# A change to a kernel

A Trainium2 kernel in raw Bass. Each change is traced through the code before it is run; then its result is given, and at the end why.

## The inputs

From the reference program:

~~~python
kernel_name = 'mk_adaln_d1_jaxref_r4_5ee368'
~~~

The reference program's inputs, by name, type and shape:

~~~text
L0_attn_x: float32 [4, 512, 512]
L0_attn_wq: float32 [512, 3072]
L0_attn_wkv_a: float32 [512, 192]
L0_attn_wkv_b: float32 [128, 4096]
L0_attn_wo: float32 [2048, 512]
L0_ffn_wa: float32 [512, 16]
L0_ffn_rg: float32 [16, 512, 256]
L0_ffn_rgb: float32 [16, 256]
L0_ffn_rw1: float32 [16, 512, 256]
L0_ffn_rb1: float32 [16, 256]
L0_ffn_rw2: float32 [16, 256, 512]
L0_ffn_rb2: float32 [16, 512]
L0_ffn_sg: float32 [2, 512, 256]
L0_ffn_sgb: float32 [2, 256]
L0_ffn_sw1: float32 [2, 512, 256]
L0_ffn_sb1: float32 [2, 256]
L0_ffn_sw2: float32 [2, 256, 512]
L0_ffn_sb2: float32 [2, 512]
L0_c: float32 [4, 512]
L0_wmod: float32 [512, 3072]
~~~

## The kernel

This version passes the check below. Parts that the changes do not touch are left out, as marked.

~~~python
from contextlib import ExitStack
import numpy as np
import concourse.bass as bass
from concourse import mybir
ALU = mybir.AluOpType
ACT = mybir.ActivationFunctionType
AX = mybir.AxisListType
F32 = mybir.dt.float32
F32R = mybir.dt.float32r
BF16 = mybir.dt.bfloat16
I32 = mybir.dt.int32
U32 = mybir.dt.uint32
B, S, D = 4, 512, 512
H, NOPE, ROPE, VD, LORA = 16, 128, 64, 128, 128
E, SH, F = 16, 2, 256
P = 128
DC = D // P
FC = F // P
TB = S // P
NT = B * TB
# ... lines 21 to 27 left out
NBLK = (B * S * TOP - E) // PB + E
NE = E + SH
VECS = 6
class Chain:
    def __init__(self, eng, sem, base=0):
        self.eng, self.sem, self.base, self.n = eng, sem, base, 0
    def after(self, ins):
        ins.then_inc(self.sem, 1)
        self.wait()
    def wait(self):
        self.n += 1
        self.eng.wait_ge(self.sem, self.base + self.n)
class Kernel:
    def __init__(self, nc, ctx, ins, out):
        self.nc, self.ctx, self.out = nc, ctx, out
        self.ins = ins
        self.sems = []
        d = lambda name, shape, dt: nc.dram_tensor(name, shape, dt, kind="Internal").ap()
        self.mod_d = d("mod_d", [B, VECS * D], F32)
        self.wqk_d = d("wqk_d", [H, P, 2, DC, P], F32)
        self.hT_d = d("hT_d", [B, P, DC, 2, S], F32)
        self.cT_d = d("cT_d", [B, P, 2, S], F32)
        self.kpe_d = d("kpe_d", [B, P, 2, S], F32)
        self.c_d = d("c_d", [B, P, TB, 2, P], F32)
        self.qpe_d = d("qpe_d", [B, H * HALF // P, P, P // HALF, S], F32)
# ... lines 53 to 57 left out
        self.h2_d = d("h2_d", [B * S, D], F32)
        self.h2T_d = d("h2T_d", [P, DC, 2, S], F32)
        self.y_d = d("y_d", [NBLK * PB, D], F32)
        self.ident = self.sb("ident", [P, P], F32)
    def sb(self, name, shape, dt, ctx=None):
        return (ctx or self.ctx).enter_context(self.nc.sbuf_tensor(name, shape, dt))
    def ps(self, name, shape, dt, ctx):
        return ctx.enter_context(self.nc.psum_tensor(name, shape, dt))
    def sem(self, name):
        self.sems.append(self.nc.alloc_semaphore(name=name))
        return self.sems[-1]
# ... lines 69 to 73 left out
def split3(nc, out, pairs):
    last = None
    for n, (sh, sl, mh, ml) in enumerate(pairs):
        nc.tensor.matmul(out, sh, mh, start=n == 0, stop=False)
        nc.tensor.matmul(out, sh, ml, start=False, stop=False)
        last = nc.tensor.matmul(out, sl, mh, start=False, stop=n == len(pairs) - 1)
    return last
class Front:
    def __init__(self, K, ctx):
        sb = lambda n, s, d: K.sb(n, s, d, ctx)
        self.x0 = sb("f_x0", [P, TB, D], F32)
        self.mask = sb("f_mask", [P, S], BF16)
        self.st = sb("f_st", [P, TB, 6], F32)
        self.mv = sb("f_mv", [P, TB, 2], F32)
# ... lines 88 to 93 stand in the diff
    def stats(self, nc, dve, b, x, seen):
        ch = Chain(dve, self.dch, b * (2 * TB))
# ... lines 96 to 106 left out
    def norm(self, nc, dve, b, x):
        dve.wait_ge(self.rstd_ok, b + 1)
        for t in range(TB):
            m = nc.vector.tensor_scalar(x[:, t], x[:, t], self.mv[:, t, 0:1], self.rs[:, t:t + 1], ALU.subtract, ALU.mult)
# ... lines 111 to 114 left out
class Batch:
    def __init__(self, K, ctx, hT):
        self.hT = hT
        self.cT = K.sb("a_cT", [P, 2, 2, S], F32R, ctx)
        self.kpe = K.sb("a_kpe", [P, 2, 2, S], F32R, ctx)
        self.cv = K.sb("a_cv", [P, TB, 2, P], F32R, ctx)
        self.wqk = K.sb("a_wqk", [P, 2, 2, DC, P], F32R, ctx)
        self.qpe = K.sb("a_qpe", [P, 2, S], F32R, ctx)
# ... lines 123 to 128 left out
        self.K = K
# ... lines 130 to 135 left out
    def raw(self, sp, b, e, q, shared):
        g_, w_, d_ = ("sg", "sw1", "sw2") if shared else ("rg", "rw1", "rw2")
        one = bass.ds(e, 1)
        row = slice(q * P, (q + 1) * P)
        f_, o = slice(q // 2 * P, (q // 2 + 1) * P), q % 2 * (D // 2)
        ins = self.K.ins
        for n, src in enumerate((ins["L0_ffn_" + g_][one, row, :], ins["L0_ffn_" + w_][one, row, :],
                                 ins["L0_ffn_" + d_][one, f_, o:o + D // 2])):
            sp.dma_start(self.rw[:, b, n * F:(n + 1) * F], src.rearrange("a p f -> (a p) f")).then_inc(self.raw_in[b], 16)
    def stored(self, eng):
        for u in range(2):
            eng.wait_ge(self.out_h[u], 16 * (B // 2 + 1 - u))
            eng.wait_ge(self.out_q[u], 16 * (B * TB // 2 + 1))
            eng.wait_ge(self.out_s[u], 32 * (H // 2))
        eng.wait_ge(self.out_k, 16 * (P // HALF + 1) * B)
        eng.wait_ge(self.out_c, 16 * B)
class Weights:
    def __init__(self, K, ctx):
        sb = lambda n, s, d: K.sb(n, s, d, ctx)
        self.spare = sb("w_spare", [P, DC, 2, S], F32)
# ... lines 156 to 160 left out
        self.wqT = sb("w_wqT", [P, D], F32)
        self.kvT = sb("w_kvT", [P, KVD], F32)
# ... lines 163 to 169 stand in the diff
    NC = LORA + ROPE
    GH = P // HALF
    NG = H // GH
    KST = 16 * (GH + 1)
    FEW = B - 1
    assert NG == TB == DC == 4 and ROPE + ROPE == P and 1 + FEW * (NG + 1) == H
# ... lines 176 to 182 stand in the diff
        wpe = sb("p_wpe", [P, DC, 2, NG, 2, P], F32R)
        wc = sb("p_wc", [P, DC, 2, 2 * P], F32R)
        mc = sb("p_mc", [P, 2, 2, DC], F32)
        hT = [sb("p_hT", [P, DC, 2, S], F32R), A.hT[:, 0]]
        ck_ = sb("p_ck", [P, 2, 2, S], F32R)
        cr_ = sb("p_cr", [P, TB, 2, P], F32R)
        qs = sb("p_qs", [P, 2, 4, S], F32R)
        xs = [X.x0, N.x]
# ... lines 191 to 198 left out
        ck = lambda b, n: A.cT[:, 0] if b == FEW and n == 0 else ck_[:, n]
        cr = lambda b: cr_ if b < FEW else A.cv
        wcst = N.h[:, :, :].rearrange("p a n -> p (a n)")[:, 0:DC * NC].rearrange("p (c n) -> p c n", c=DC)
        wst = qs[:, :, :, :].bitcast(F32).rearrange("p a b n -> p (a b n)").rearrange("p (c n) -> p c n", c=DC)
        px = K.ps("p_px", [P, 2, S], F32, ctx)
        pc = K.ps("p_pc", [P, 2, S], F32, ctx)
        pq = K.ps("p_pq", [P, 2, 2, S], F32, ctx)
        pw, pm = pq[:, 1, 0], pq[:, 1, 1]
        pr = pc[0:B, 1]
        w_in, wc_in, t_in, w_hi, w_lo = (K.sem("p_w_in"), K.sem("p_wc_in"), X.t_in, K.sem("p_w_hi"), K.sem("p_w_lo"))
        x_n, x_t, mc_ok = X.x_n, K.sem("p_x_t"), K.sem("p_mc_ok")
# ... lines 210 to 214 left out
        out_h, out_q, out_k, out_c = A.out_h, A.out_q, A.out_k, A.out_c
        const_in, c_in, silu, cs_t, cs_ok = (K.sem("w_const_in"), K.sem("w_c_in"), K.sem("w_silu"), K.sem("w_cs_t"),
                                             K.sem("w_cs_ok"))
        wm_in = [K.sem("w_wm_in0"), K.sem("w_wm_in1")]
        row_mm, row_ok, col_t, col_ok = K.sem("w_row_mm"), K.sem("w_row_ok"), K.sem("w_col_t"), K.sem("w_col_ok")
        mask_in, mask_z, k_in = K.sem("w_mask_in"), K.sem("w_mask_z"), K.sem("p_k_in")
        mod_mm, mod_ev, mod_ok, dch = K.sem("w_mod_mm"), K.sem("w_mod_ev"), K.sem("w_mod_ok"), K.sem("w_dch")
        mod_out = [K.sem("w_mod_out0"), K.sem("w_mod_out1")]
        in_s, out_s = [K.sem("w_in0"), K.sem("w_in1")], A.out_s
        tr, ev, mm, s_hi, s_lo = K.sem("w_tr"), K.sem("w_ev"), K.sem("w_mm"), K.sem("w_hi"), K.sem("w_lo")
        def store_q(sp, b, g):
# ... lines 226 to 232 stand in the diff
                u = h % 2
                sp.dma_start(W.wq[:, u], K.ins["L0_attn_wq"].rearrange("(c p) n -> p c n", p=P)[
                    :, :, h * QD:h * QD + NOPE]).then_inc(in_s[u], 16)
                sp.dma_start(W.wkv[:, u], K.ins["L0_attn_wkv_b"][:, h * KVD:(h + 1) * KVD]).then_inc(in_s[u], 16)
                sp.dma_start(W.wo[:, u], K.ins["L0_attn_wo"][h * VD:(h + 1) * VD, :]).then_inc(in_s[u], 16)
            def load_mod(v):
                sp.dma_start(W.wm[:, v % 2], K.ins["L0_wmod"].rearrange("(c p) (v n) -> v p c n", p=P, n=D)[v]
                             ).then_inc(wm_in[v % 2], 16)
            def head(h):
# ... lines 242 to 246 left out
                sp.dma_start(K.wqk_d[h:h + 1].rearrange("a p s c n -> p (a s) (c n)"),
                             W.hl[:, u].bitcast(F32)).then_inc(out_s[u], 16)
                sp.dma_start(K.mhl_d[h // 2, :, u], W.ml[:, u].bitcast(F32)).then_inc(out_s[u], 16)
# ... lines 250 to 266 left out
            def store_mod(v):
                sp.wait_ge(mod_ok, v - 1)
                sp.dma_start(K.mod_d[:, v * D:(v + 1) * D], W.mrow[:, v % 2]).then_inc(mod_out[v % 2], 16)
            sp.dma_start(K.ident[:, :], K.ins["c_const"][0]).then_inc(const_in, 16)
            sp.dma_start(cs, K.ins["L0_c"]).then_inc(c_in, 16)
            load_x(0)
            load_mod(0)
            sp.dma_start(wcst[:, :, :], K.ins["L0_attn_wkv_a"].rearrange("(c p) n -> p c n", p=P)).then_inc(wc_in, 16)
            load_mod(1)
            load(0)
            wqv = K.ins["L0_attn_wq"].rearrange("(c p) (h q) -> p c h q", p=P, q=QD)
            for c in range(DC):
                sp.dma_start(wst[:, c].rearrange("p (h q) -> p h q", q=ROPE), wqv[:, c, :, NOPE:QD]).then_inc(w_in, 16)
            sp.dma_start(maskf, K.ins["c_const"][1]).then_inc(mask_in, 16)
            load_x(1)
            load(1)
            sp.dma_start(N.rows[:, :, :], K.ins["c_rope"].rearrange("a p n -> p a n")).then_inc(t_in, 16)
            sp.wait_ge(row_mm, 2)
            load_mod(2)
            load_mod(3)
            head(0)
            for b in range(FEW):
# ... lines 289 to 295 left out
                for g in range(NG):
# ... lines 297 to 299 left out
                        store_k(b)
                    elif g == 2:
# ... lines 302 to 312 stand in the diff
                sp.wait_ge(out_s[u], 32 * (H // 2))
                sp.wait_ge(mod_out[u], 16 * (len(MODS) // 2))
            for i in range(2):
# ... lines 316 to 321 stand in the diff
            store_q(sp, b, 0)
            sp.wait_ge(out_q[0], 16 * (b * NG // 2 + 2))
            for i in range(2):
                A.load_q(sp, i, i)
# ... lines 326 to 329 left out
        def gpsimd(pool):
# ... lines 331 to 338 left out
            nc.gpsimd.memset(X.half[:, :], -0.5).then_inc(X.pch, 1)
            pool.wait_ge(X.pch, 1)
            X.rstd(nc, pool, 0)
            nc.gpsimd.memset(X.mask[:, 0:S - P], 0.0).then_inc(mask_z, 1)
            pool.wait_ge(mask_in, 16)
            nc.gpsimd.tensor_copy(X.mask[:, S - P:S], maskf).then_inc(mask_z, 1)
            X.rstd(nc, pool, 1)
            for b in range(B):
                for g in range(NG):
                    add(b, g)
                    if g == NG - 1 and b + 2 < B:
                        X.rstd(nc, pool, b + 2)
                    q_low(b, g)
            pool.wait_ge(q_lo, B * NG)
        def scalar(act):
# ... lines 354 to 365 left out
            def take(h):
                act.wait_ge(tr, h + 1)
                nc.scalar.activation(W.wqT[:, :], pw, ACT.Copy).then_inc(ev, 1)
                nc.scalar.activation(W.kvT[:, :], pm[:, 0:KVD], ACT.Copy).then_inc(ev, 1)
            def high(h):
# ... lines 371 to 374 left out
                nc.scalar.activation(W.hl[:, u, 0], pw, ACT.Copy).then_inc(s_hi, 1)
                nc.scalar.activation(W.ml[:, u, 0], pm, ACT.Copy).then_inc(s_hi, 1)
# ... lines 377 to 439 left out
        def vector(dve):
            ch = Chain(dve, dch)
            def columns(b):
                nc.vector.tensor_copy(mc[:, b % 2], modcol[:, batch(b)]).then_inc(mc_ok, 1)
            def stats(b):
                X.stats(nc, dve, b, xs[b % 2], (b % 2, b // 2 * 16 + 16))
            def norm(b):
                X.norm(nc, dve, b, xs[b % 2])
                columns(b)
            def h_whole_low(b, c):
                v = b % 2
                dve.wait_ge(h_hi, b * DC + c + 1)
                nc.vector.tensor_scalar(hf[:, c % 2], px[:, c % 2], mc[:, v, 1, c:c + 1], mc[:, v, 0, c:c + 1],
                                        ALU.mult, ALU.add).then_inc(h_full, 1)
                dve.wait_ge(h_full, b * DC + c + 1)
                nc.vector.tensor_tensor(hT[v][:, c, 1], hf[:, c % 2], hT[v][:, c, 0].bitcast(F32), ALU.subtract).then_inc(h_lo, 1)
            def low(h):
                u = h % 2
                dve.wait_ge(s_hi, 2 * h + 1)
                nc.vector.tensor_tensor(W.hl[:, u, 1], pw, W.hl[:, u, 0].bitcast(F32), ALU.subtract).then_inc(s_lo, 1)
                dve.wait_ge(s_hi, 2 * h + 2)
                nc.vector.tensor_tensor(W.ml[:, u, 1], pm, W.ml[:, u, 0].bitcast(F32), ALU.subtract).then_inc(s_lo, 1)
# ... lines 462 to 475 stand in the diff
                    ch.after(nc.vector.tensor_scalar(m, m, 0.25, None, ALU.max))
                    ch.after(nc.vector.tensor_tensor(m, m, W.msgn[:, :], ALU.mult))
                dve.sem_inc(mod_ok, 1)
# ... lines 479 to 481 left out
            def rope_key(b):
                dve.wait_ge(cp, b * 2 + 2)
                dve.wait_ge(rot, b * NG + 1)
                nc.vector.tensor_tensor(qc[:, 0, 0], pc[:, 1], tab[:, 2], ALU.mult)
                nc.vector.tensor_tensor(qc[ROPE:P, 1, 0], pc[0:ROPE, 1], tab[0:ROPE, 3], ALU.mult)
                nc.vector.tensor_tensor(qc[0:ROPE, 1, 0], pc[ROPE:P, 1], tab[ROPE:P, 3], ALU.mult).then_inc(k_rd, 1)
# ... lines 488 to 496 left out
            def rotate(b, g):
# ... lines 498 to 500 left out
                for k in range(2):
                    m = nc.vector.tensor_tensor(qc[:, k], src, tab[:, k:k + 1].broadcast_to([P, 2, S]), ALU.mult)
                m.then_inc(q_rd, 1)
            dve.sem_inc(q_rd, 2)
            for credit in (r_lo, k_rd, rot):
                dve.sem_inc(credit, 1)
# ... lines 507 to 513 stand in the diff
            nc.vector.tensor_copy(W.mrow[:, 0], pw[0:B]).then_inc(row_ok, 1)
            dve.wait_ge(w_hi, 5)
            nc.vector.tensor_tensor(wc[:, :, 1, 0:P], wcst[:, :, 0:LORA], wc[:, :, 0, 0:P].bitcast(F32), ALU.subtract).then_inc(w_lo, 1)
# ... lines 517 to 523 left out
            nc.vector.tensor_scalar(W.mrow[:, 1], pm[0:B], 1.0, None, ALU.add).then_inc(row_ok, 1)
# ... lines 525 to 540 left out
            for b in range(B):
# ... lines 542 to 546 left out
                for g in range(NG):
# ... lines 548 to 558 left out
                    if (b, g) in MODS:
                        mod_row(MODS[b, g])
# ... lines 561 to 563 left out
        def tensor(pe):
# ... lines 565 to 584 left out
            def transposes(h):
# ... lines 586 to 589 left out
                for c in range(DC):
                    nc.tensor.transpose(pw[:, c * P:(c + 1) * P], W.wq[:, u, c], K.ident[:, :])
                for n in range(2):
                    t = nc.tensor.transpose(pm[:, n * P:(n + 1) * P], W.wkv[:, u, n * P:(n + 1) * P], K.ident[:, :])
                t.then_inc(tr, 1)
            def products(h):
                pe.wait_ge(ev, 2 * h + 2)
                for c in range(DC):
                    nc.tensor.matmul(pw[:, c * P:(c + 1) * P], W.wqT[:, c * P:(c + 1) * P], W.kvT[:, 0:P], start=True, stop=True)
                nc.tensor.matmul(pm, W.kvT[:, P:2 * P], W.wo[:, h % 2], start=True, stop=True).then_inc(mm, 1)
            def mod(b, v):
                pe.wait_ge(k_rd, b + 2)
                if v > 2:
# ... lines 603 to 609 stand in the diff
                return product(pq[:, s, e], b, lambda c, w: wpe[:, c, w, g, e])
            pe.wait_ge(const_in, 16)
            pe.wait_ge(silu, 2)
            for c in range(DC):
                t = nc.tensor.transpose(pw[:, c * B:(c + 1) * B], csg[:, c * P:(c + 1) * P], K.ident[0:B, 0:B])
            t.then_inc(cs_t, 1)
            pe.wait_ge(cs_ok, 1)
# ... lines 617 to 623 stand in the diff
                    x_trans(0, 0)
                    x_trans(0, 1)
            pe.wait_ge(row_ok, 2)
            for v in range(2):
                for c in range(DC):
                    o = (v * DC + c) * B
                    t = nc.tensor.transpose(pc[:, 0, o:o + B], W.mrow[:, v, c * P:(c + 1) * P], K.ident[0:B, 0:B])
# ... lines 631 to 636 left out
            for b in range(FEW):
# ... lines 638 to 640 left out
                if b:
                    pe.wait_ge(mod_ev, min(2 * b, len(MODS)))
                latent(b, 1)
                products(head_l(b))
                for g in range(NG):
# ... lines 646 to 652 left out
                    if (b, g) in MODS:
                        mod(b, MODS[b, g])
# ... lines 655 to 672 left out
class SecondNorm:
    def __init__(self, K, ctx):
        self.K = K
        sb = lambda n, s, d: K.sb(n, s, d, ctx)
# ... lines 677 to 693 left out
    def prepare(self, pool):
        nc, ins = self.K.nc, self.K.ins["L0_ffn_sb2"]
        self.chain = Chain(pool, self.pch)
        self.cleared()
        self.chain.after(nc.gpsimd.memset(self.half[:, :], -0.5))
        for e in range(SH):
            pool.dma_start(self.t[:, e], ins[e:e + 1, :].broadcast_to([P, D])).then_inc(self.loaded, 16)
# ... lines 701 to 705 left out
    def load(self, pool, b):
        K = self.K
        pool.dma_start(self.x[:, :, :], K.ins["L0_attn_x"][b].rearrange("(t p) n -> p t n", p=P)).then_inc(self.loaded, 16)
        pool.dma_start(self.rows[:, :, :].rearrange("p v n -> p (v n)"),
                       K.mod_d[b:b + 1, 2 * D:6 * D].broadcast_to([P, 4 * D])).then_inc(self.loaded, 16)
    def steps(self, pool, b):
        K, nc, tt = self.K, self.K.nc, self.K.nc.gpsimd.tensor_tensor
        ch = self.chain
        x, t, h = self.x, self.t, self.h
        def tiles(out, a, b_, op, sem):
            for i in range(TB):
                ins = tt(out[:, i:i + 1], a[:, i:i + 1], b_(i), op)
                if sem is ch.sem:
                    ins.then_inc(sem, 1)
# ... lines 720 to 722 left out
            else:
                ins.then_inc(sem, 1)
        row = lambda v: lambda i: self.rows[:, v:v + 1].broadcast_to([P, 1, D])
        tile_of = lambda src: lambda i: src[:, i:i + 1]
        tiles(t, self.acc, row(0), ALU.mult, ch.sem)
# ... lines 728 to 731 left out
        for i in range(TB):
            nc.gpsimd.tensor_scalar(self.h[:, i], self.x[:, i], self.mv[:, i, 0:1], self.rs[:, i:i + 1],
                                    ALU.subtract, ALU.mult).then_inc(ch.sem, 1)
            ch.n += 1
        pool.wait_ge(ch.sem, ch.base + ch.n)
        tiles(h, h, row(2), ALU.mult, ch.sem)
        tiles(h, h, row(1), ALU.add, ch.sem)
        pool.dma_start(K.h2_d[b * S:(b + 1) * S].rearrange("(t p) n -> p t n", p=P), h[:, :, :]).then_inc(self.h2_out, 16)
        tiles(t, h, lambda i: self.b2[:, :].unsqueeze(1).broadcast_to([P, 1, D]), ALU.add, ch.sem)
        tiles(t, t, row(3), ALU.mult, ch.sem)
        tiles(x, x, tile_of(t), ALU.add, ch.sem)
    def last_share(self, dve, i):
        if i == 0:
            dve.wait_ge(self.loaded, 16 * SH + 32 * B)
        self.K.nc.vector.tensor_tensor(self.acc[:, i], self.acc[:, i], self.rows[:, 0], ALU.mult)
# ... lines 747 to 763 left out
    def last_scaled(self, dve, h):
        dve.wait_ge(self.rstd_ok, 1)
        for i in range(TB):
            self.K.nc.vector.tensor_scalar(h[:, i], self.x[:, i], self.mv[:, i, 0:1], self.rs[:, i:i + 1],
                                           ALU.subtract, ALU.mult).then_inc(self.dch, 1)
    def last_modulated(self, dve, h, v, op, n, done=None):
        for i in range(TB):
            dve.wait_ge(self.dch, n * TB + i + 1)
            ins = self.K.nc.vector.tensor_tensor(h[:, i], h[:, i], self.rows[:, v], op).then_inc(self.dch, 1)
# ... lines 773 to 775 left out
    def last_base(self, ch, h, gate, i):
        tt = self.K.nc.vector.tensor_tensor
        ch.after(tt(h[:, i], h[:, i], self.b2[:, :], ALU.add))
        ch.after(tt(h[:, i], h[:, i], gate[:, :], ALU.mult))
# ... lines 780 to 792 left out
def stage_attention(K, N, X, A, front, rotated, mask_z):
    nc = K.nc
    front_sync, front_gpsimd, front_scalar, front_vector, front_tensor, last_query, last_rows = front
# ... lines 796 to 798 left out
    CW = 2 * F + D // 2
    EXTRA = SH * DC
    with ExitStack() as ctx:
        sb = lambda n, s, d: K.sb(n, s, d, ctx)
# ... lines 803 to 816 stand in the diff
        psY = K.ps("a_psY", [P, 512], F32, ctx)
        psT = K.ps("a_psT", [P, 2, 512], F32, ctx)
        psS = K.ps("a_psS", [P, 3, 512], F32, ctx)
        psZ = K.ps("a_psZ", [P, 512], F32, ctx)
# ... lines 821 to 828 left out
        ot, ac = K.sem("a_ot"), K.sem("a_ac")
        mh_in = [K.sem("a_mh_in0"), K.sem("a_mh_in1")]
# ... lines 831 to 836 stand in the diff
                  (psT[:, 1], slice(OFF[3], OFF[3] + 4 * P), [(3, 0), (1, P)]),
                  (psX[:, 0:2 * P], slice(OFF[2], OFF[2] + 2 * P), [(2, 0)])]
        HALF_ = [(slice(0, 2 * P), [(0, 0, 2), (1, 0, 1)]), (slice(2 * P, S), [(0, 2, 2), (1, 1, 2), (2, 0, 2), (3, 0, 1)])]
        ends = [psS[:, 2], psZ[:, :]]
# ... lines 841 to 879 left out
        with nc.Block() as block:
            @block.sync
            def _(sp):
                load_w = lambda g, u: A.load_w(sp, g, u)
                load_q = lambda g, u: A.load_q(sp, g, u)
                raw = lambda b, e, q, shared: A.raw(sp, b, e, q, shared)
                def load_m(n, v):
                    sp.dma_start(mh[:, v].rearrange("p u s n -> p (u s n)").bitcast(F32),
                                 K.mhl_d[bass.ds(n % PAIRS, 1)].rearrange("a p u s n -> (a p) (u s n)")).then_inc(mh_in[v], 16)
                def keep(b, e, q):
                    one, o = bass.ds(e, 1), q % 2 * (D // 2)
                    sp.dma_start(K.w1s_d[one, :, q].rearrange("a p s f -> (a p) s f"),
                                 ws[:, b, :, 0:2 * F].bitcast(F32)).then_inc(ws_out[b], 16)
                    sp.dma_start(K.w2s_d[one, :, q // 2, :, o:o + D // 2].rearrange("a p s n -> (a p) s n"),
                                 ws[:, b, :, 2 * F:CW].bitcast(F32)).then_inc(ws_out[b], 16)
                def head(g, e, v, u, early, phase, more):
# ... lines 896 to 901 left out
                    if u and early > 1:
# ... lines 903 to 922 left out
                            raw(u, e + v, (q + 2) % 4, False)
                def four(m, early, phase, ends=False):
# ... lines 925 to 931 stand in the diff
                load_w(2, 0)
                last_rows(sp)
                A.stored(sp)
# ... lines 935 to 950 left out
            def _(pool):
# ... lines 952 to 957 left out
                    pool.dma_start(kpe[:, s].rearrange("p s n -> p (s n)").bitcast(F32),
                                   K.kpe_d[b].rearrange("p s n -> p (s n)")).then_inc(b_in[s], 16)
# ... lines 960 to 968 stand in the diff
                load(1)
                pool.wait_ge(h_in[1], 16)
# ... lines 971 to 994 left out
                pool.dma_start(N.h[:, :, :], K.h2_d[0:S].rearrange("(t p) n -> p t n", p=P)).then_inc(K.rows_in, 16)
                pool.wait_ge(N.loaded, 16 * SH + 32 * B)
            @block.scalar
            def _(act):
                def exps(g):
                    for i in range(TB):
                        act.wait_ge(mx, g * 4 + i + 1)
                        nc.scalar.activation(pr[i], pr[i], ACT.Exp, bias=nmax[:, i:i + 1], scale=-1.0,
                                             accum_out=rsum[:, i:i + 1]).then_inc(ex, 1)
                def shares(g):
                    act.wait_ge(rc, g + 1)
                    for i in range(TB):
                        nc.scalar.activation(pr[i], pr[i], ACT.Copy, scale=rinv[:, i:i + 1]).then_inc(nr, 1)
# ... lines 1008 to 1010 left out
                def o_high(n, half, bank=psY[:, :]):
                    act.wait_ge(pv, n * 2 + half + 1)
                    nc.scalar.activation(oT[:, :, 0, HALF_[half][0]], two_of(bank), ACT.Copy).then_inc(o_hi, 1)
# ... lines 1014 to 1017 left out
                def split_high(b, i):
                    act.wait_ge(raw_in[b], (i // 2) * 48 + 48)
                    act.wait_ge(ws_out[b], (i // 2) * 32 + 32)
                    nc.scalar.activation(ws[:, b, 0], rw[:, b], ACT.Copy).then_inc(sp_hi, 1)
                def pair(n, v, early, last, phase, _):
                    for u in range(2):
                        g = n * 2 + u
                        todo = chunks(g, u, phase)
                        exps(g)
                        if not u and early:
                            if early == 1:
                                A.stored(act)
                            o_high(n - 1, 0)
                        split_high(*todo[0])
                        shares(g)
                        if not (last and u):
                            q_high(g + 1)
                        for c in todo[1:]:
                            split_high(*c)
                        if not u and early:
# ... lines 1038 to 1045 left out
                for half in range(2):
                    o_high(B * PAIRS - 1, half, (psY if half == 0 else psX)[:, :])
            @block.vector
            def _(dve):
# ... lines 1050 to 1056 left out
                def softmax(g, between):
                    for i in range(TB):
# ... lines 1059 to 1061 left out
                        nc.vector.tensor_tensor_reduce(out=pr[i], in0=score[i][:, 0:w], in1=mask[:, S - w:S], scale=-1.0,
                                                       scalar=3e38, op0=ALU.add, op1=ALU.min,
                                                       accum_out=nmax[:, i:i + 1]).then_inc(mx, 1)
# ... lines 1065 to 1070 stand in the diff
                                                   op0=ALU.mult, op1=ALU.subtract).then_inc(q_lo, 1)
                def o_low(n, half, bank=psY[:, :]):
                    cols = HALF_[half][0]
                    dve.wait_ge(o_hi, n * 2 + half + 1)
                    nc.vector.tensor_tensor(oT[:, :, 1, cols], two_of(bank), oT[:, :, 0, cols].bitcast(F32),
# ... lines 1076 to 1080 left out
                def split_low(b, i):
                    dve.wait_ge(sp_hi, i + 1)
                    nc.vector.tensor_tensor(ws[:, b, 1], rw[:, b], ws[:, b, 0].bitcast(F32), ALU.subtract).then_inc(sp_lo, 1)
                def add_out(n, t, src=psZ[:, :]):
# ... lines 1085 to 1088 left out
                def pair(n, v, early, last, phase, norm):
                    for u in range(2):
                        g = n * 2 + u
                        todo = chunks(g, u, phase)
                        first = u and early
                        softmax(g, lambda: add_out(n - 1, 1) if first else None)
                        if early and not u:
                            o_low(n - 1, 0)
# ... lines 1097 to 1102 stand in the diff
                            add_out(n - 1, 2)
                        for c in todo[1:]:
                            split_low(*c)
                        if first and not last:
                            add_out(n - 1, 3, psY[:, :])
                        if early and not u:
# ... lines 1109 to 1117 left out
                for half in range(2):
                    o_low(B * PAIRS - 1, half, (psY if half == 0 else psX)[:, :])
# ... lines 1120 to 1127 left out
            def _(pe):
# ... lines 1129 to 1149 left out
                def values(n, half, bank=psY[:, :], ahead=0):
# ... lines 1151 to 1157 left out
                    for m, (j, i, k, cs, ps) in enumerate(parts):
                        o = OFF[j] + i * P
# ... lines 1160 to 1165 stand in the diff
                        for j, o in parts:
                            for i in range(j, TB):
                                m = nc.tensor.transpose(dst[:, o + (i - j) * P:o + (i - j + 1) * P],
                                                        pr[i][:, j * P:(j + 1) * P], K.ident[:, :])
                        m.then_inc(pt, 1)
                def output(n, v, t, dst=psZ[:, :], ahead=0):
# ... lines 1172 to 1175 left out
                    split3(nc, dst, [(oT[:, u, 0, q], oT[:, u, 1, q], mh[:, v, u, 0], mh[:, v, u, 1])
                                           for u in range(2)]).then_inc(ot, 1)
                def pair(n, v, early, last, *_):
# ... lines 1179 to 1184 stand in the diff
                            else:
# ... lines 1186 to 1191 stand in the diff
                                if not last:
                                    output(n - 1, 1 - v, 3, psY[:, :], 1)
# ... lines 1194 to 1209 left out
def stage_ffn(K, N, w1):
# ... lines 1211 to 1221 left out
    with ExitStack() as ctx:
        sb = lambda n, s, d, c=ctx: K.sb(n, s, d, c)
        w2 = sb("s_w2", [P, SH, FC, 2, D], F32R)
        ring1 = sb("s_ring1", [P, B, DC, 2, S], F32R)
# ... lines 1226 to 1229 left out
        late = ring1[:, 1]
        ys = sb("s_y", [P, 2, D], F32)
        gbr = sb("s_gb", [P, D], F32)
        with ExitStack() as own:
            lt = sb("s_lt", [2 * E, S], F32, own)
# ... lines 1235 to 1252 left out
        row = sb("s_row", [P, 2], F32)
# ... lines 1254 to 1284 left out
        before = small[:, E:E + E * E].rearrange("p (e f) -> p e f", f=E)
# ... lines 1286 to 1292 left out
        pg = K.ps("s_pg", [P, 2, 2, S], F32, ctx)
        po = K.ps("s_po", [P, 2, D], F32, ctx)
        px = K.ps("s_px", [P, S], F32, ctx)
        pl = K.ps("s_pl", [P, S], F32, ctx)
        pr, pn = pl[:, NT * E:2 * NT * E], pl[:, 0:E]
        py = pl[:, 0:FC * PB]
        pgf = pg[:, :, :, :].rearrange("p a b n -> p (a b) n")
        final = {LAST: [po[:, 0], po[:, 1], px[:, :], pl[:, :]], 2: [pg[:, 0, 0], pg[:, 0, 1], pg[:, 1, 0], pg[:, 1, 1]]}
        sem = lambda n: K.sem("s_" + n)
# ... lines 1302 to 1341 left out
        with nc.Block() as block:
            @block.sync
            def _(sp):
                def rows(b, s):
                    sp.dma_start(hx[:, s], K.h2_d[b * S:(b + 1) * S].rearrange("(t p) n -> p t n", p=P)).then_inc(hx_in[s], 16)
# ... lines 1347 to 1355 left out
                def gbs(b):
                    sp.dma_start(gbr[:, :], K.mod_d[b:b + 1, 5 * D:6 * D].broadcast_to([P, D])).then_inc(gb_in, 16)
# ... lines 1358 to 1360 left out
                sp.dma_start(waf[:, :, :], K.ins["L0_ffn_wa"].rearrange("(c p) e -> p c e", p=P)).then_inc(wa_in, 16)
                sp.dma_start(bst[0:SH], K.ins["L0_ffn_sgb"]).then_inc(wa_in, 16)
                sp.dma_start(bst[SH:2 * SH], K.ins["L0_ffn_sb1"]).then_inc(wa_in, 16)
# ... lines 1364 to 1366 left out
                sp.dma_start(small, K.ins["c_small"].broadcast_to([P, NS])).then_inc(c_in, 16)
                sp.dma_start(row[:, 0:1], K.ins["c_row"]).then_inc(c_in, 16)
                sp.dma_start(trif, K.ins["c_const"][2]).then_inc(c_in, 16)
# ... lines 1370 to 1378 left out
                sp.dma_start(K.h2_d[LAST * S:B * S].rearrange("(t p) n -> p t n", p=P), h3[:, :, :]).then_inc(h3_out, 16)
                for p in (0, 32):
                    for n, (name, o) in enumerate((("rgb", 0), ("rb1", F))):
                        sp.dma_start(braw[p:p + E, 0, o:o + F], K.ins["L0_ffn_" + name]).then_inc(br_in, 16)
                    sp.dma_start(braw[p:p + E, 1], K.ins["L0_ffn_rb2"]).then_inc(br_in, 16)
# ... lines 1384 to 1433 left out
                for b in range(B):
                    sp.dma_start(gb4[:, b], K.mod_d[b:b + 1, 5 * D:6 * D].broadcast_to([P, D])).then_inc(g4_in, 16)
# ... lines 1436 to 1447 left out
            def _(pool):
# ... lines 1449 to 1453 left out
                for n in range(NP):
                    nc.gpsimd.tensor_scalar(spots[:, n], line, low[:, n // NT, n % NT:n % NT + 1], ids[:, n % NT:n % NT + 1],
                                            ALU.is_equal, ALU.mult).then_inc(spots_ok, 1)
# ... lines 1457 to 1592 left out
            def _(dve):
# ... lines 1594 to 1600 left out
                def times(b, m):
# ... lines 1602 to 1604 left out
                    v.scalar_tensor_tensor(out=ys[:, m % 2], in0=pg[:, m % 2, 1], scalar=bT[:, m % FC, SH + m // FC:SH + m // FC + 1],
                                           in1=ys[:, m % 2], op0=ALU.add, op1=ALU.mult).then_inc(y_ok, 1)
# ... lines 1607 to 1609 left out
                def update(b, t):
# ... lines 1611 to 1615 left out
                    tt_(ys[:, t % 2], po[:, t % 2], gbr[:, :], ALU.mult).then_inc(so_ok, 1)
# ... lines 1617 to 1660 left out
                def last_spots(ns):
                    for n in ns:
                        v.tensor_scalar(spots[:, n], line, low[:, n // NT, n % NT:n % NT + 1], ids[:, n % NT:n % NT + 1],
                                        ALU.is_equal, ALU.mult).then_inc(last_ok, 1)
# ... lines 1665 to 1766 left out
                def step(j, u):
# ... lines 1768 to 1771 left out
                    tt_(y2[:, u % 2], pg[:, u % 2, 0, F:2 * F], y2[:, u % 2], ALU.mult).then_inc(em, 1)
# ... lines 1773 to 1791 left out
                def combine(its):
                    n = done[0]
                    for i in its:
                        t = turns[i]
                        dve.wait_ge(a_ok, i + 1)
                        v.scalar_tensor_tensor(out=at[:, i % NA], in0=got[i % NG][:, i % (NG // 2) * TOP + 1], scalar=wt[:, 1, t:t + 1],
                                               in1=at[:, i % NA], op0=ALU.mult, op1=ALU.add).then_inc(cch, 1)
                    for k, i in enumerate(its):
                        dve.wait_ge(cch, n + k + 1)
                        tt_(at[:, i % NA], at[:, i % NA], gb4[:, turns[i] // TB], ALU.mult).then_inc(cch, 1)
# ... lines 1802 to 1808 left out
                def weighted(i):
                    dve.wait_ge(a_ok, i + 1)
                    v.scalar_tensor_tensor(out=at[:, i % NA], in0=got[i % NG][:, i % (NG // 2) * TOP + 1],
                                           scalar=wt[:, 1, turns[i]:turns[i] + 1], in1=at[:, i % NA],
                                           op0=ALU.mult, op1=ALU.add).then_inc(cch, 1)
                    done[0] += 1
                def finish(i):
# ... lines 1816 to 1821 left out
                    tt_(a, a, gb4[:, b], ALU.mult).then_inc(cch, 1)
# ... lines 1823 to 2095 left out
def program(nc, ins, out):
    with ExitStack() as ctx:
        K = Kernel(nc, ctx, ins, out)
        K_N = ExitStack()
        with K_N:
            N = SecondNorm(K, K_N)
            with ExitStack() as own:
                W = Weights(K, own)
# ... lines 2104 to 2106 left out
            with ExitStack() as att:
                A = Batch(K, att, hT)
                X = Front(K, att)
# ... lines 2110 to 2115 left out
def constants():
# ... lines 2117 to 2126 left out
    row = np.arange(P, dtype=np.float32)[:, None]
    return {"c_rope": rope, "c_const": const, "c_small": small, "c_row": row}
def kernel(**inputs):
# ... lines 2130 to 2132 left out
    arrays, ins = {}, {}
    for name, a in [(n, inputs[n]) for n in _INS] + list(constants().items()):
        a = np.ascontiguousarray(a)
        arrays[f"in_{name}"] = a
        ins[name] = nc.dram_tensor(f"in_{name}", a.shape, mybir.dt.from_np(a.dtype), kind="ExternalInput").ap()
# ... lines 2138 to 2141 left out
~~~

## The check

Each version is built for the chip and then run in the instruction-level simulator with its race detector on. The run must end, and the outputs must be finite and agree with the reference within bounds. A version can fail by a data race, a semaphore race, a deadlock, NaN or inf, wrong values, a read of memory that it has not written, or a refusal by the build. The simulator fills memory that was never written with NaN and refuses most reads of bytes that still belong to an earlier tile.

## Change 1, to the kernel above

~~~diff
--- before.py
+++ after.py
@@ -88,6 +88,7 @@
         self.ve = sb("f_ve", [P, TB], F32)
         self.rs = sb("f_rs", [P, TB], F32)
         self.half = sb("f_half", [P, TB], F32)
+        self.csT = sb("f_csT", [P, DC, B], F32)
         self.x_in, self.t_in = [K.sem("p_x_in0"), K.sem("p_x_in1")], K.sem("p_t_in")
         self.pch, self.dch, self.step_v = K.sem("p_pch"), K.sem("p_dch"), K.sem("p_step_v")
         self.var_ok, self.rstd_ok, self.x_n = K.sem("p_var_ok"), K.sem("p_rstd_ok"), K.sem("p_x_n")
@@ -163,7 +164,6 @@
         self.wm = sb("w_wm", [P, 2, DC, D], F32)
         self.mrow = sb("w_mrow", [B, 2, D], F32)
         self.msgn = sb("w_msgn", [B, D], F32)
-        self.csT = sb("w_csT", [P, DC, B], F32)
 def stage_front(K, N, X, A, W, modcol):
     nc = K.nc
     NQ = H * ROPE
@@ -176,7 +176,7 @@
     batch = lambda f: (f + 1) % B
     head_l = lambda b: 1 + b * (NG + 1)
     head_g = lambda b, g: head_l(b) + 1 + g
-    MODS = {(0, 1): 2, (0, 3): 3, (1, 1): 4, (1, 3): 5}
+    MODS = {(0, 1): 2, (0, 3): 3}
     CHUNKS = {0: [0], 1: [1], 2: [2, 3], 3: []}
     with ExitStack() as ctx:
         sb = lambda n, s, d: K.sb(n, s, d, ctx)
@@ -226,7 +226,7 @@
             sp.wait_ge(q_lo, b * NG + g + 1)
             sp.dma_start(K.qpe_d[batch(b), g].rearrange("p k n -> p (k n)"),
                          qs[:, g % 2].rearrange("p k n -> p (k n)").bitcast(F32)).then_inc(out_q[g % 2], 16)
-        def sync(sp):
+        def sync(sp, late):
             def load_x(b):
                 sp.dma_start(xs[b % 2][:, :, :], K.ins["L0_attn_x"][batch(b)].rearrange("(t p) n -> p t n", p=P)).then_inc(X.x_in[b % 2], 16)
             def load(h):
@@ -302,11 +302,7 @@
                         store_c(b)
                     head(head_g(b, g))
                     if (b, g) in MODS:
-                        v = MODS[b, g]
-                        if v + 2 < VECS:
-                            sp.wait_ge(mod_mm, v - 1)
-                            load_mod(v + 2)
-                        store_mod(v)
+                        store_mod(MODS[b, g])
             b = FEW
             store_q(sp, b - 1, NG - 1)
             for u in range(2):
@@ -316,6 +312,7 @@
                 A.load_w(sp, i, i)
                 A.raw(sp, i, 0, i, False)
             sp.wait_ge(k_lo, b + 1)
+            late()
             for k in range(GH):
                 sp.dma_start(A.kpe[k::GH, 0].rearrange("p s n -> p (s n)").bitcast(F32),
                              ck_[k * HALF:(k + 1) * HALF, 1].rearrange("p s n -> p (s n)").bitcast(F32)).then_inc(k_in, 16)
@@ -462,14 +459,9 @@
             def mod_row(v):
                 m = W.mrow[:, v % 2]
                 dve.wait_ge(mod_mm, v - 1)
-                if v >= 4:
-                    dve.wait_ge(mod_out[v % 2], 16)
-                if v == 4:
-                    nc.vector.tensor_scalar(m, pr, 1.0, None, ALU.add).then_inc(mod_ev, 1)
-                else:
-                    nc.vector.tensor_copy(m, pr).then_inc(mod_ev, 1)
+                nc.vector.tensor_copy(m, pr).then_inc(mod_ev, 1)
                 dve.wait_ge(mod_ev, v - 1)
-                if v in (2, 5):
+                if v == 2:
                     ch.after(nc.vector.tensor_scalar(W.msgn[:, :], m, 0.0, 2.0, ALU.is_ge, ALU.mult))
                     ch.after(nc.vector.tensor_scalar(W.msgn[:, :], W.msgn[:, :], -1.0, None, ALU.add))
                     ch.after(nc.vector.tensor_tensor(m, m, W.msgn[:, :], ALU.mult))
@@ -507,7 +499,7 @@
             dve.wait_ge(silu, 1)
             nc.vector.tensor_tensor(csg, csg, cs, ALU.mult).then_inc(silu, 1)
             dve.wait_ge(cs_t, 1)
-            nc.vector.tensor_copy(W.csT[:, :, :], pw[:, 0:DC * B].rearrange("p (c b) -> p c b", b=B)).then_inc(cs_ok, 1)
+            nc.vector.tensor_copy(X.csT[:, :, :], pw[:, 0:DC * B].rearrange("p (c b) -> p c b", b=B)).then_inc(cs_ok, 1)
             stats(0)
             X.norm(nc, dve, 0, xs[0])
             dve.wait_ge(row_mm, 1)
@@ -603,7 +595,7 @@
                     pe.wait_ge(mod_ev, v - 2)
                 pe.wait_ge(wm_in[v % 2], v // 2 * 16 + 16)
                 for c in range(DC):
-                    m = nc.tensor.matmul(pr, W.csT[:, c], W.wm[:, v % 2, c], start=c == 0, stop=c == DC - 1)
+                    m = nc.tensor.matmul(pr, X.csT[:, c], W.wm[:, v % 2, c], start=c == 0, stop=c == DC - 1)
                 m.then_inc(mod_mm, 1)
             def queries(b, g, e):
                 s = g % 2 if b == FEW else 0
@@ -617,7 +609,7 @@
             for v, row in enumerate((pw, pm)):
                 pe.wait_ge(wm_in[v], 16)
                 for c in range(DC):
-                    m = nc.tensor.matmul(row[0:B], W.csT[:, c], W.wm[:, v, c], start=c == 0, stop=c == DC - 1)
+                    m = nc.tensor.matmul(row[0:B], X.csT[:, c], W.wm[:, v, c], start=c == 0, stop=c == DC - 1)
                 m.then_inc(row_mm, 1)
                 if v == 0:
                     pe.wait_ge(x_n, 1)
@@ -803,14 +795,17 @@
         hT, cT, kpe, cv = A.hT, A.cT, A.kpe, A.cv
         wqk, qpe, rw, w_in, q_in, raw_in = A.wqk, A.qpe, A.rw, A.w_in, A.q_in, A.raw_in
         qT = sb("a_qT", [P, 2, S], F32R)
-        prs = sb("a_pr", [P, TB * (TB + 1) // 2 * P], F32)
-        pr = [prs[:, i * (i + 1) // 2 * P:(i + 1) * (i + 2) // 2 * P] for i in range(TB)]
         pT = sb("a_pT", [P, 2, 2, NPT], F32R)
-        ws = sb("a_ws", [P, 2, 2, CW], F32R)
         stat = sb("a_stat", [P, 4, TB], F32)
         nmax, rsum, rinv = stat[:, 0], stat[:, 1], stat[:, 2]
         oT = sb("a_oT", [P, 2, 2, S], F32R)
+        wm = sb("a_wm", [P, 2, DC, D], F32)
         mh = sb("a_mh", [P, 2, 2, 2, D], F32R)
+        prs = sb("a_pr", [P, TB * (TB + 1) // 2 * P], F32)
+        pr = [prs[:, i * (i + 1) // 2 * P:(i + 1) * (i + 2) // 2 * P] for i in range(TB)]
+        ws = sb("a_ws", [P, 2, 2, CW], F32R)
+        mrow = sb("a_mrow", [B, 2, D], F32)
+        msgn = wm[0:B, 0, 0]
         acc = N.acc
         mask = X.mask
         psX = K.ps("a_psX", [P, 512], F32, ctx)
@@ -831,6 +826,9 @@
         ws_out = [K.sem("a_ws_out0"), K.sem("a_ws_out1")]
         sp_hi, sp_lo = K.sem("a_sp_hi"), K.sem("a_sp_lo")
         step_d = K.sem("a_step_d")
+        wm_in, mod_mm, mod_ev = [K.sem("a_wm_in0"), K.sem("a_wm_in1")], K.sem("a_mod_mm"), K.sem("a_mod_ev")
+        mod_ch, mod_out = K.sem("a_mod_ch"), K.sem("a_mod_out")
+        spare_bank = [psZ[0:B, :], psY[0:B, :]]
         N.sems("a_")
         score = [psS[:, 0, 0:P], psS[:, 0, P:3 * P], psS[:, 1, 0:3 * P], psS[:, 2, :]]
         groups = [(psT[:, 0], slice(0, 4 * P), [(0, 0)]),
@@ -925,7 +923,11 @@
                     for v in range(2):
                         for u in range(2):
                             head(m * 4 + v * 2 + u, m, v, u, min(early + v, 4), phase, not (ends and v))
-                front_sync(sp)
+                def load_wm():
+                    for u in range(2):
+                        sp.dma_start(wm[:, u], K.ins["L0_wmod"].rearrange("(c p) (v n) -> v p c n", p=P, n=D)[4 + u]
+                                     ).then_inc(wm_in[u], 16)
+                front_sync(sp, load_wm)
                 for v in range(2):
                     load_m(v, v)
                 sp.wait_ge(qp, 1)
@@ -960,9 +962,20 @@
                 def load_c(b):
                     pool.dma_start(cv[:, :, :, :].rearrange("p t s n -> p (t s n)").bitcast(F32),
                                    K.c_d[b].rearrange("p t s n -> p (t s n)")).then_inc(c_in, 16)
+                def signs():
+                    ch, m = Chain(pool, mod_ch), mrow[:, 1]
+                    pool.wait_ge(mod_ev, 2)
+                    ch.after(nc.gpsimd.tensor_scalar(msgn, m, 0.0, 2.0, ALU.is_ge, ALU.mult))
+                    ch.after(nc.gpsimd.tensor_scalar(msgn, msgn, -1.0, None, ALU.add))
+                    ch.after(nc.gpsimd.tensor_tensor(m, m, msgn, ALU.mult))
+                    ch.after(nc.gpsimd.tensor_scalar(m, m, 0.25, None, ALU.max))
+                    ch.after(nc.gpsimd.tensor_tensor(m, m, msgn, ALU.mult))
+                    pool.dma_start(K.mod_d[:, 4 * D:6 * D], mrow[:, :, :].rearrange("b v n -> b (v n)")).then_inc(mod_out, 16)
                 front_gpsimd(pool)
                 N.prepare(pool)
+                signs()
                 pool.wait_ge(pv, 2)
+                pool.wait_ge(mod_out, 16)
                 N.load(pool, 0)
                 pool.wait_ge(pv, 3)
                 A.stored(pool)
@@ -1065,6 +1078,12 @@
                     between()
                     dve.wait_ge(ex, g * 4 + 4)
                     nc.vector.reciprocal(rinv, rsum).then_inc(rc, 1)
+                def mod_row(u):
+                    dve.wait_ge(mod_mm, u + 1)
+                    if u:
+                        nc.vector.tensor_copy(mrow[:, u], spare_bank[u]).then_inc(mod_ev, 1)
+                    else:
+                        nc.vector.tensor_scalar(mrow[:, u], spare_bank[u], 1.0, None, ALU.add).then_inc(mod_ev, 1)
                 def q_low(g):
                     dve.wait_ge(q_hi, g + 1)
                     nc.vector.scalar_tensor_tensor(out=qT[:, 1], in0=psX[:, :], scalar=SCALE, in1=qT[:, 0].bitcast(F32),
@@ -1097,6 +1116,8 @@
                         split_low(*todo[0])
                         if not (last and u):
                             q_low(g + 1)
+                        if not early:
+                            mod_row(u)
                         if early and not u:
                             add_out(n - 1, 0)
                         if first:
@@ -1160,6 +1181,11 @@
                         last = nc.tensor.matmul(two_of(bank)[:, :, (2 - k) * P:2 * P], cv[:, j, cs],
                                                 pT[:, :, ps, o:o + k * P], start=m == 0, stop=m == len(parts) - 1)
                     last.then_inc(pv, 1)
+                def mod(u):
+                    pe.wait_ge(wm_in[u], 16)
+                    for c in range(DC):
+                        m = nc.tensor.matmul(spare_bank[u], X.csT[:, c], wm[:, u, c], start=c == 0, stop=c == DC - 1)
+                    m.then_inc(mod_mm, 1)
                 def transposes(g):
                     pe.wait_ge(nr, g * 4 + 4)
                     for k, (dst, _, parts) in enumerate(groups):
@@ -1179,6 +1205,8 @@
                     for u in range(2):
                         g = n * 2 + u
                         scores(g, u)
+                        if early == 1 and not u:
+                            pe.wait_ge(mod_ev, 2)
                         if early:
                             if u:
                                 output(n - 1, 1 - v, 1)
@@ -1186,6 +1214,8 @@
                                 values(n - 1, 0)
                         if not (last and u):
                             qproj(g + 1, 1 - u, g)
+                        if not early:
+                            mod(u)
                         if early:
                             if u:
                                 output(n - 1, 1 - v, 2)
~~~

### Trace

1. Hunks in order.
- `X.csT` (64 B per partition) is added to Front, and `W.csT` goes.
- `MODS` shrinks from four entries to two.
- `sync` takes `late`. Its `load_mod(v + 2)` block goes, and `late()` follows `sp.wait_ge(k_lo, b + 1)`.
- The front `mod_row` loses its cases for v = 4 and 5. The csT writer and readers are renamed.
- Attention SBUF is reordered to qT, pT, stat, oT, wm (new), mh, prs, ws, mrow (new), with `msgn` a view of wm.
- New semaphores are wm_in (two), mod_mm, mod_ev, mod_ch and mod_out. `spare_bank` is psZ and psY, rows 0:4.
- SP gains `load_wm`, Pool `signs` and a `mod_out` wait, DVE `mod_row(u)`, and PE `mod(u)` plus a `mod_ev` wait.

2. Front counts. `load_mod(2)` and `load_mod(3)` are already issued after `row_mm` 2. `store_mod(2)` waits mod_ok 1 and `store_mod(3)` waits 2, and each front `mod_row` gives one. The tail wait `16 * (len(MODS) // 2)` is 16, and each `mod_out[u]` gets one store. PE's `min(2 * b, len(MODS))` gives 2 for b = 1 and 2. The removed waits for v >= 4 had only v = 4 and 5 to serve. These counts balance.

3. csT. DVE writes `X.csT` before `cs_ok`, and PE waits `cs_ok`. X lives in `att`, which spans the attention stage, and the tile is no longer among the W bytes. It still holds the right data when `mod(u)` reads it.

4. The PSUM rows. psZ is the eighth bank in allocation order, which is where the front's `pq[:, 1, 1]` lay, and psS covers the other pq banks. Does `mod(0)` overwrite a bank the front still reads? `rotate` reads both e halves and increments `q_rd` on its last instruction. `scores(0, 0)` uses psS and precedes `mod(0)` on PE, but its waits are left out. psY gets `mod(1)`. The first `values(0, 0)` into psY comes after `pe.wait_ge(mod_ev, 2)`, and `output` into psZ follows later still. That wait closes the reuse.

5. Deadlock. In pair 0, u = 0, PE does scores(0), qproj(1) and mod(0). DVE does softmax(0), split_low, q_low(1), then `mod_row(0)` waiting mod_mm 1. PE needs only wm_in, whose DMA SP issued inside front_sync. For u = 1 mod_mm is 2 and mod_ev reaches 2. Pool waits mod_ev 2 in `signs`, and nothing printed before that point on DVE or PE needs Pool's later work. No cycle appears.

6. Values. Row 4 gets plus one in `mrow[:, 0]`. Row 5 is copied to `mrow[:, 1]`, then signed and clamped as v = 5 was. The pool chain waits after each step. `msgn` covers `wm[0:4, 0, 0]`, which `mod(0)` has finished reading once mod_ev is 2. The DMA writes columns 4D:6D, and `mod_out` 16 precedes `N.load(pool, 0)`. Pool's compute in `signs` touches SBUF only, so none of its operands is in PSUM, which GpSimd cannot access.

7. Addresses. Front and attention share one running block: `front_sync(sp, load_wm)` is called inside attention's block, while the p_ tensors come from a stack already closed. If both stacks start at the same base, front bytes per partition are wpe 0 to 32768, wc to 40960, mc to 41024, hT[0] to 57408, ck to 65600, cr to 69696, qs to 86080 (slot 0 to 77888, slot 1 after). Attention before the change was qT 4096, pr 5120, pT 20480 (NPT 1280), ws 12288, stat 48, oT 8192, mh 16384, total 66608. It never reached qs.

8. After the change: qT to 4096, pT to 24576, stat to 24624, oT to 32816, wm to 49200, mh to 65584, pr to 70704, ws to 82992, mrow to 87088. The new top is about 1 KiB above the front's printed 86080. The space limit cannot be formed, because N, A and lines 191 to 198 are partly left out. What is new is that pr covers cr and the first 1008 bytes of qs, ws covers both qs slots, and mrow covers qs slot 1's tail.

9. Is qs dead when these are written? Batch FEW = 3 stores group 0 in `store_q(sp, b, 0)`, and SP waits `out_q[0]` for 16 * 8. `stored` asks for 16 * 9 on each slot, so at least one more store per slot follows. SP runs `sp.wait_ge(qp, 1)`, `load_w(2, 0)`, `last_rows(sp)`, `A.stored(sp)`, so the last query store is issued once attention has started. The body of `last_rows` is left out, but its name and place before `A.stored` fit a remaining group.

10. The writers. ACT's pair 0 runs `exps(0)`, then `split_high(*todo[0])`, which writes `ws[:, b, 0]`. Its waits are `raw_in[b]` 48, fed by the `A.raw` in front_sync, and `ws_out[b]` 32, whose first credit comes from a line not shown. `A.stored(act)` is reached only when `early == 1`, in pair 1. So no printed wait on out_q stands between the DMA reading qs and ACT writing ws at 70704 to 82992. DVE's `mod_row(0)` writes mrow at 82992 after waiting only mod_mm. Pool's finished q_lo says qs was filled, not that the DMA has read it. The Trainium skill's DMA page says a transfer is known to have finished only at its full completion increment, and these writers do not wait for it.

11. `load_wm` at `late()` writes wc, mc and half of hT[0]. Value k_lo 4 follows cp, so latent(3) is done with wc. The batch 2 store to `hT_d` also reads hT[0], under out_h[0], and no printed line of the tail before `late()` waits on out_h[0]. The old mh reached hT[0] only after front_sync ended, with lines 326 to 329 between. This is a second possible unordered overwrite, resting on lines not shown.

12. Weighing. Arithmetic, counts, banks and progress hold. The moved pr, ws and mrow landing on qs while its last stores are in flight is the strongest fault, and the wm load over hT[0] is a further doubt. The first is a set of unordered writes against DMA reads, which the race detector would report. The forecast is a data race, with some doubt from the hidden credit and waits.

Verdict before the run: it fails with a data race (chance of passing: 40 in 100).

### Result

The version failed with a data race.

~~~text
RaceCondition: Single-core race (core 0)
WRITE(a_pr) without proper synchronization with prior op READ(p_qs) which is Pool instruction #57, but this WRITE is only synchronized with Pool instructions through #56.
Prior Instruction I-1092 :  PL TensorTensor wait:S[p_q_hi]>=15 out=[dt.float32r@p_qs_set+512:[[4096, 128], [1024, 2], [1, 512]]] in=[dt.float32@n_h_set:[[2048, 128], [1, 1024]], dt.float32@p_qs_set:[[4096, 128], [1024, 2], [1, 512]]] op=AluOpType.subtract  update:S[p_q_lo]++1
Current Instruction I-3073 : DVE TENSOR_TENSOR_REDUCE_ADD_MIN out=[dt.float32@a_pr_set+768:[[1280, 128], [1, 512]], dt.float32@a_stat_set+3:[[16, 128], [1, 1]]] in=[dt.float32@a_psS_set+1024:[[1536, 128], [1, 512]], dt.bfloat16@f_mask_set:[[512, 128], [1, 512]], 300000000000000000000000000000000000000, -1] isa_opcode=174 verify=True op_name=TENSOR_TENSOR_REDUCE_ADD_MIN rd1_en=True subdim=0 shape=CustomDveShape.TTSS imm2=0.0 row=1 perf_max=0 stateful=False 
~~~

## Trying a fix

Step 12 named this overlap of pr on qs, from step 8's addresses: `a_pr+768` is `pr[3]`, bytes 68656 to 70704, over qs slot 0 from 69696. Pool #57, waiting `p_q_hi` 15, is `q_low(3, 2)`; DVE never waits for it. One wait before pair 0 also covers ws and mrow.

~~~diff
--- before.py
+++ after.py
@@ -1107,4 +1107,6 @@
                     nc.vector.tensor_tensor(acc[:, t], src, acc[:, t], ALU.add).then_inc(ac, 1)
                 def pair(n, v, early, last, phase, norm):
+                    if not early:
+                        A.stored(dve)
                     for u in range(2):
                         g = n * 2 + u
~~~

The full `out_q` counts follow the last stores, which follow `q_lo`, so DVE is ordered after Pool's reads and the DMA reads. ACT inherits this through `mx` before `split_high`, Pool through `mod_ev`. SP reaches the last of these stores after `qp` 1, likely needing no softmax, so a deadlock is unlikely. The wm load over hT[0] and hidden tensors above 86080 remain the main doubts. Chance of passing: 77 in 100.

The patched version passed the check.

The run bears out that the wait in DVE's first pair cures the race; ordering of ws and mrow was not tested alone, nor the version on a chip. "bytes 68656 to 70704" is false: 68672 to 70720. "is `q_low(3, 2)`" and "never" rest on left-out lines. `A.stored(dve)` also waits `out_h`, `out_s`, `out_k` and `out_c`, more than the reported race needs. The `out_q` waits alone would likely suffice for qs, but `pr` also covers cr, whose stores `out_c` appears to count, so a narrower wait is open (not run).

## Why change 1 failed

The rule is the message's: a write must be ordered after the earlier read of its bytes, whichever engine or DMA made that read. Before the change, the layout protected these lines: pr sat behind qT, at 4096 to 9216, over wpe, so softmax needed no wait for the query stores. The Trainium skill's overview calls unsynchronised concurrent access a real hazard, so a chip could store corrupted queries (not run).

The trace in hindsight. The forecast was right. Steps 8 to 10 decided it, but by a neighbouring pair. Step 10 follows ACT's ws and DVE's mrow against "the DMA reading qs"; it never follows the `pr` writer, and the reported earlier access is Pool's own read. Step 10 also takes "Pool's finished q_lo" for granted, while the message shows that Pool's subtract was not ordered before DVE's write. Step 12, "while its last stores are in flight", has the same gap.

Step 7's "stat 48" is false: 16 floats are 64 bytes, as the message's row of 16 shows. Its "total 66608" is therefore 66624, step 8's "first 1008 bytes" is 1024, and the new layout's addresses from stat's end on in steps 8 and 10 are 16 bytes too low.

Step 10's ws fault is possible but undecided: the message does not report it, and the first `ws_out` credit is in a line left out (not run). In the patched version ACT's `exps(0)` waits `mx`, which DVE raises after the new wait, so ws follows the stores. Step 11's doubt is settled only for the simulator: the patched version leaves `load_wm` where it was, and its `wm`, at 32832 to 49216, still covers part of hT[0]. Steps 4, 9, 10 and 11 leaned on left-out lines.

To carry over. When buffers of a later stage are reordered over an earlier stage's bytes, recompute each moved buffer's range, and for each first write into it find what orders that write after the last accesses of the same bytes: reads and writes, by compute engines as well as by DMAs.
